# A change to a kernel

A Trainium2 kernel in Tile. Each change is traced through the code before it is run; then its result is given, and at the end why.

## The inputs

From the reference program:

~~~python
kernel_name = 'mk_cond_seq_d2_seqx_r4_2b03b8'
~~~

The reference program's inputs, by name, type and shape:

~~~text
x: float32 [32, 64, 512]
pos_BxS: int32 [32, 64]
cond_2048: float32 [32, 512]
L0_cond_ln1_w: float32 [512]
L0_cond_ln1_tw: float32 [512, 512]
L0_cond_ln2_w: float32 [512]
L0_cond_ln2_tw: float32 [512, 512]
L0_cond_Wq: float32 [512, 512]
L0_cond_Wk: float32 [64, 512]
L0_cond_Wv: float32 [64, 512]
L0_cond_Wo: float32 [512, 512]
L0_cond_Wg: float32 [2048, 512]
L0_cond_Wu: float32 [2048, 512]
L0_cond_Wd: float32 [512, 2048]
L1_cond_W_ada: float32 [1024, 512]
L1_cond_b_ada: float32 [1024]
L1_cond_Wq: float32 [512, 512]
L1_cond_Wkd: float32 [128, 512]
L1_cond_Wku: float32 [128, 128]
L1_cond_Wvu: float32 [128, 128]
L1_cond_Wo: float32 [512, 512]
~~~

## The kernel

This version passes the check below. Parts that the changes do not touch are left out, as marked.

~~~python
from contextlib import ExitStack
import numpy as np
import concourse.bass as bass
import concourse.tile as tile
from concourse import mybir
from concourse._compat import with_exitstack
from concourse.masks import make_identity
F32 = mybir.dt.float32
I32 = mybir.dt.int32
AF = mybir.ActivationFunctionType
ALU = mybir.AluOpType
AX = mybir.AxisListType
PSUM = bass.MemoryType.PSUM
P = 128
B, S, D = 32, 64, 512
T = B * S
KC = D // P
UT = 256
US = UT // S
NU = T // UT
HT = UT // 2
FF = 2048
NP = FF // P // 2
HD0, HALF0 = 64, 32
HD1, HALF1 = 32, 16
NKV1 = 4
LAT = 128
# ... lines 28 to 36 left out
TURN = (0.15911865234375, 3.628432750701904e-05, 6.4192136051133275e-09, 1.4247115856860781e-12)
ROUND = 12582912.0
WARM = 11
TWO_PI = float(np.nextafter(np.float32(2 * np.pi), np.float32(0)))
C_COND, C_VECS, C_CS1, C_MASK, C_FREQ = 0, KC * B, KC * B + 16, KC * B + 16 + 2 * S, KC * B + 20 + 2 * S
C_ALL = C_FREQ + 1
class Job:
    def __init__(self, pieces, total=1.0, rank=0):
        self.pieces, self.total, self.rank = pieces, total, rank
        self.done, self.ready = 0.0, 0.0
class Order:
    def __init__(self):
        self.now = 0.0
    def run(self, jobs, until=(), width=99):
        waiting = [j for j in jobs if j.rank > 0]
        live = [j for j in jobs if j.rank <= 0]
        while True:
            while waiting and sum(j.rank > 0 for j in live) < width:
                live.append(waiting.pop(0))
            if not live or (until and not any(j in live + waiting for j in until)):
                return live + waiting
            able = [j for j in live if j.ready <= self.now] or [min(live, key=lambda j: j.ready)]
            job = min(able, key=lambda j: (max(j.rank, 0), j.done / j.total))
            self.now = max(self.now, job.ready)
            got = next(job.pieces, None)
            if got is None:
                live.remove(job)
                continue
            cost, latency = got
            self.now += cost
            job.done += cost
            job.ready = self.now + latency
@with_exitstack
def two_blocks(ctx: ExitStack, tc: tile.TileContext, a: dict, out: bass.AP):
    nc = tc.nc
    const = ctx.enter_context(tc.tile_pool(name="const", bufs=1))
    wk = ctx.enter_context(tc.tile_pool(name="wk", bufs=2))
    dram = ctx.enter_context(tc.tile_pool(name="dram", bufs=1, space=bass.MemoryType.DRAM))
    psum = ctx.enter_context(tc.tile_pool(name="psum", bufs=2, space=PSUM))
    BANKS = {"at": 2, "gu": 2, "acc": 4}
    def bank(tag, name):
        return psum.tile([P, 512], F32, tag=tag, name=name, bufs=BANKS[tag])
    homes = {"now": ("at",), "n": 0}
    def abank(name):
        tags = homes["now"]
        homes["n"] += 1
        return bank(tags[homes["n"] % len(tags)], name)
    def fixed(tag, shape, dtype=F32):
        return const.tile(shape, dtype, tag=tag, name=tag)
    def work(tag, shape, name, bufs=2):
        return wk.tile(shape, F32, tag=tag, name=name, bufs=bufs)
    ident = fixed("ident", [P, P])
# ... lines 89 to 92 left out
    for _ in range(WARM):
        nc.tensor.matmul(idle[:, :P], ones, ones, start=True, stop=True)
    spread = fixed("spread", [P, US, P])
    nc.gpsimd.memset(spread, 0.0)
    for q in range(US):
        rows = slice(q * HALF0, (q + 1) * HALF0)
        block = ident[rows, rows].unsqueeze(1).to_broadcast([HALF0, 4, HALF0])
        nc.gpsimd.tensor_copy(spread[rows, q].rearrange("p (q f) -> p q f", f=HALF0), block)
    sign_of = fixed("sign_of", [P, 1])
    nc.vector.memset(sign_of[:64], 1.0)
    nc.vector.memset(sign_of[64:], -1.0)
    eps0 = fixed("eps0", [P, 1])
    nc.gpsimd.memset(eps0, EPS0)
    eps1 = fixed("eps1", [P, 1])
    nc.gpsimd.memset(eps1, EPS1)
    quarter = fixed("quarter", [P, 1])
    nc.gpsimd.memset(quarter, float(np.float32(np.pi / 2)))
    small = fixed("small", [P, C_ALL])
    nc.sync.dma_start(small, a["small"])
    condT = small[:, C_COND:C_VECS].rearrange("p (k b) -> p k b", b=B)
    vecs = small[:, C_VECS:C_CS1]
    cs1 = small[:, C_CS1:C_MASK].rearrange("p (w s) -> p w s", s=S)
    kmask = small[:, C_MASK:C_FREQ]
    freq = small[:, C_FREQ:C_ALL]
    kblk0 = [fixed(f"kblk0{i}", [P, US, 2, S]) for i in range(2)]
    vblk0 = [fixed(f"vblk0{i}", [P, US, 2, S]) for i in range(2)]
    vblk1 = [fixed(f"vblk1{i}", [P, US, 2, 2 * HD1]) for i in range(2)]
    s0a = fixed("s0a", [P, KC, B])
    s0b = fixed("s0b", [P, KC, B])
    s1 = fixed("s1", [P, KC, B])
    t1 = fixed("t1", [P, KC, B])
    angle = fixed("angle", [P, 2, NU * S])
    wqkv = fixed("wqkv", [P, KC, 640])
    wo0 = fixed("wo0", [P, KC, D])
    wq1 = fixed("wq1", [P, KC, D])
# ... lines 128 to 131 left out
    XB = 5
    def load_x(u):
        xt = work("x", [P, KC, UT], f"x_{u}", XB)
        nc.sync.dma_start(xt, a["x"][u])
        x_units[u] = xt
    MW = 4
    OF = {"P1": (4, "B11"), "P6": (1, "T2"), "P5": (0, "T1"), "P7": (2, "T3")}
    OF |= {"P2": (5, "B21"), "P3": (3, "B22"), "P4": (6, "T4")}
    kept = [dram.tile([P, 4, 2 * P], F32, tag=f"sums{i}", name=f"sums{i}") for i in range(3 * NP)]
# ... lines 141 to 146 left out
    def load_sets(upto):
        for n in range(len(sets), min(upto, len(sequence))):
            m, q = sequence[n]
            i = 3 * (q % NP) + m
            t = work("mw", [P, 7, 2 * P], f"set_{n}", MW)
            nc.sync.dma_start(t[:, 4:7], a["wmlp"][i][:, 0:3])
            if q < NP:
                odd[n] = work("a21", [P, 2 * P], f"a21_{n}", 2)
                nc.sync.dma_start(odd[n], a["wmlp"][i][:, 3])
            else:
                nc.sync.dma_start(t[:, 0:4], kept[i])
            sets[n] = t
    def combine(n):
        if n < len(sequence) and sequence[n][1] < NP:
            t, a21 = sets[n], odd[n]
            e = nc.gpsimd if n < 2 else nc.vector
            e.tensor_tensor(t[:, 0], a21, t[:, 6], ALU.add)
            e.tensor_tensor(t[:, 1], t[:, 0], t[:, 4], ALU.subtract)
            e.tensor_tensor(t[:, 2], t[:, 4], a21, ALU.subtract)
            nc.gpsimd.tensor_tensor(t[:, 3], t[:, 5], t[:, 1], ALU.subtract)
    def done_with(m, q):
        n = place[m, q]
        if q < NP:
            nc.sync.dma_start(kept[3 * (q % NP) + m], sets[n][:, 0:4])
        load_sets(n + 1 + MW)
    mods = []
    def load_mod(i):
        mods.append([])
        for j, tag in enumerate((("mw", "mw"), ("mw", "mw"), ("h2", "h2"), ("sq", "kb1"))[i]):
            bufs = {"mw": MW, "h2": 2}.get(tag, 1)
            t = work(tag, [P, KC, D // 2], f"mod_{i}_{j}", bufs)
            nc.sync.dma_start(t, a["mod"][i][:, :, j * 256 : (j + 1) * 256])
            mods[i] += [t[:, :, c * P : (c + 1) * P] for c in range(2)]
    load_mod(0)
    load_x(0)
    positions = []
    def load_positions(u0):
        t = work("pos", [P, 2 * S], f"pos_{u0}", 1).bitcast(I32)
        nc.sync.dma_start(t, a["pos"][:, u0 * S : (u0 + 2) * S])
        positions.append(t)
# ... lines 187 to 191 left out
    def modulation(i):
        dst = (s0a, s0b, s1, t1)[i]
        ps = abank(f"ps_mod{i}")
        for k in range(KC):
            for c in range(KC):
                nc.tensor.matmul(
                    ps[c * B : (c + 1) * B, :P],
                    condT[:, k, :],
                    mods[i][c][:, k, :],
                    start=(k == 0),
                    stop=(k == KC - 1),
                )
        rows = work("latT1", [P, UT], f"rows_{i}", 1)[:, :P]
        nc.vector.tensor_copy(rows, ps[:, :P])
        yield 1.2, 0.5
# ... lines 207 to 217 left out
    def angles(u0):
        cols = slice(u0 * S, (u0 + 2) * S)
        def some(tag, name, cols=512, bufs=2):
            return work(tag, [P, cols], f"{name}_{u0}", bufs)[:, : 2 * S]
        posi = positions.pop()
        posf, sign = some("u", "posf"), some("v", "sign")
        ang, lo, hi, prod = some("p0", "ang"), some("p0", "lo"), some("pT0", "hi", 512, 1), some("r0", "prod", UT, 1)
        acc, rnd = angle[:, 0, cols], angle[:, 1, cols]
        nc.vector.tensor_copy(posf, posi)
        nc.vector.tensor_scalar(sign, posf, 0.0, None, ALU.is_ge)
        nc.vector.tensor_scalar(sign, sign, 2.0, -1.0, ALU.mult, ALU.add)
        nc.vector.tensor_tensor(posf, posf, sign, ALU.mult)
        nc.vector.tensor_scalar(ang, posf, freq, None, ALU.mult)
        nc.vector.scalar_tensor_tensor(lo, ang, 4097.0, ang, ALU.mult, ALU.subtract)
        nc.vector.scalar_tensor_tensor(hi, ang, 4097.0, lo, ALU.mult, ALU.subtract)
        nc.vector.tensor_tensor(lo, ang, hi, ALU.subtract)
        def fraction(dst, src):
            nc.vector.tensor_scalar(rnd, src, ROUND, ROUND, ALU.add, ALU.subtract)
            nc.vector.tensor_tensor(dst, src, rnd, ALU.subtract)
        first = True
        for piece, turn in ((hi, 0), (hi, 1), (lo, 0), (hi, 2), (lo, 1)):
            nc.vector.tensor_scalar(prod, piece, TURN[turn], None, ALU.mult)
            if first:
                fraction(acc, prod)
                first = False
            else:
                fraction(prod, prod)
                nc.vector.tensor_tensor(acc, acc, prod, ALU.add)
        nc.vector.scalar_tensor_tensor(acc, lo, TURN[2], acc, ALU.mult, ALU.add)
        nc.vector.scalar_tensor_tensor(acc, ang, TURN[3], acc, ALU.mult, ALU.add)
        fraction(prod, acc)
        nc.vector.tensor_scalar(lo, prod, 0.25, None, ALU.add)
        fraction(hi, lo)
        nc.scalar.activation(acc, hi, AF.Sin, scale=TWO_PI)
        nc.scalar.activation(rnd, prod, AF.Sin, scale=TWO_PI)
        nc.vector.tensor_tensor(rnd, rnd, sign, ALU.mult)
        if u0 + 2 < NU:
            load_positions(u0 + 2)
    def first_angles(u):
        cols = slice(u * S, (u + 1) * S)
        big = work("hc", [P, 768], f"turns_{u}")
        prods = big[:, : 5 * S].rearrange("p (k c) -> p k c", c=S)
        rnds = big[:, 5 * S : 10 * S].rearrange("p (k c) -> p k c", c=S)
        posf, f = big[:, 10 * S : 11 * S], big[:, 11 * S :]
        few = work("u", [P, 512], f"few_{u}").rearrange("p (k c) -> p k c", c=S)
        ang, lo, hi, acc, size, sign, sine = (few[:, k] for k in range(7))
        nc.vector.tensor_copy(posf, positions[0][:, cols])
        nc.scalar.activation(ang, posf, AF.Abs, scale=freq)
        nc.vector.scalar_tensor_tensor(lo, ang, 4097.0, ang, ALU.mult, ALU.subtract)
        nc.vector.scalar_tensor_tensor(hi, ang, 4097.0, lo, ALU.mult, ALU.subtract)
        nc.vector.tensor_tensor(lo, ang, hi, ALU.subtract)
        nc.scalar.activation(sign, posf, AF.Sign)
        for k, (piece, turn) in enumerate(((hi, 0), (hi, 1), (hi, 2), (lo, 0), (lo, 1))):
            nc.scalar.mul(prods[:, k], piece, TURN[turn])
        nc.vector.tensor_scalar(rnds, prods, ROUND, ROUND, ALU.add, ALU.subtract)
        nc.vector.tensor_tensor(prods, prods, rnds, ALU.subtract)
        nc.vector.tensor_reduce(acc, prods.rearrange("p k c -> p c k"), AX.X, ALU.add)
        nc.vector.scalar_tensor_tensor(acc, lo, TURN[2], acc, ALU.mult, ALU.add)
        nc.vector.scalar_tensor_tensor(acc, ang, TURN[3], acc, ALU.mult, ALU.add)
        nc.vector.tensor_scalar(rnds[:, 0], acc, ROUND, ROUND, ALU.add, ALU.subtract)
        nc.vector.tensor_tensor(f, acc, rnds[:, 0], ALU.subtract)
        nc.scalar.activation(size, f, AF.Abs)
        nc.scalar.activation(angle[:, 0, cols], size, AF.Sin, scale=-TWO_PI, bias=quarter)
        nc.scalar.activation(sine, f, AF.Sin, scale=TWO_PI)
        nc.vector.tensor_tensor(angle[:, 1, cols], sine, sign, ALU.mult)
    def spread_out(ps, of):
        for b in range(US):
            nc.tensor.matmul(ps[..., b, :], spread[:, b], of, start=True, stop=True)
    def tables(u, r):
        ps = abank(f"tab_{u}").rearrange("p (i b s) -> p i b s", i=2, s=S)
        spread_out(ps, angle[:, :, u * S : (u + 1) * S])
        cs = work("cs", [P, 2, UT], f"cs_{u}", 1)
        cos, sin = cs[:, 0], cs[:, 1]
        ps = ps.rearrange("p i b s -> p i (b s)")
        nc.vector.tensor_tensor(cos, ps[:, 0], r, ALU.mult)
        nc.vector.scalar_tensor_tensor(sin, ps[:, 1], sign_of, r, ALU.mult, ALU.mult)
        return cos, sin
# ... lines 295 to 301 left out
        ps = abank(f"tab_{u}").rearrange("p (i b s) -> p i b s", i=2, s=S)
# ... lines 303 to 306 left out
        ps = ps.rearrange("p i b s -> p i (b s)")
# ... lines 308 to 312 left out
    def per_seq(s, u):
        return s[:, :, US * u : US * (u + 1)].unsqueeze(3).to_broadcast([P, KC, US, S])
    def by_seq(ap):
        return ap.rearrange("p c (b s) -> p c b s", s=S)
    def all_chunks(row):
        return row.unsqueeze(1).to_broadcast([P, KC, UT])
    RING = {"h": 2, "p": 2, "pT1": 2}
    def space(room, tag, columns, name):
        if tag in room:
            return room[tag].pop(0)[:, :columns]
        return work(tag + room["ring"], [P, columns], f"{name}", RING.get(tag, RING.get(tag + room["ring"], 1)))
    def tile4(room, tag, name):
        return space(room, tag, KC * UT, name).rearrange("p (c t) -> p c t", t=UT)
    def total_of(room, t, name):
        total = space(room, "tot", UT, f"tot_{name}")
        nc.gpsimd.tensor_tensor(t[:, 0:2], t[:, 0:2], t[:, 2:4], ALU.add)
        nc.gpsimd.tensor_tensor(total, t[:, 0], t[:, 1], ALU.add)
        return total
    def mean_of(parts, name):
        ps = abank(name)
        for k, part in enumerate(parts):
            nc.tensor.matmul(ps[:, :UT], ones, part, start=(k == 0), stop=(k == len(parts) - 1))
        return ps[:, :UT]
    def inverse_root(mean, eps, r):
        nc.scalar.activation(r, mean, AF.Sqrt, bias=eps)
        nc.vector.reciprocal(r, r)
    def root_by_quarters(parts, eps, r, name):
        ps = abank(name)
        for k, part in enumerate(parts):
            for b in range(US):
                nc.tensor.matmul(
                    ps[b * HALF0 : (b + 1) * HALF0, :S],
                    ones[:, :HALF0],
                    part[:, b * S : (b + 1) * S],
                    start=(k == 0),
                    stop=(k == len(parts) - 1),
                )
        inverse_root(ps[:, :S], eps, r)
    def root_row(parts, eps, room, name):
        r = space(room, "r", UT, f"r_{name}")[:, :S]
        root_by_quarters(parts, eps, r, f"qs_{name}")
        pr = abank(f"row_{name}")[:, :UT]
        spread_out(pr.rearrange("p (b s) -> p b s", s=S), r)
        return pr
    def rms(u, s, h, room, name):
        x = x_units[u]
        lean = "lean" in room
        sq = tile4(room, "h", f"sq_{name}") if lean else work("sq", [P, KC, UT], f"sq_{name}", 1)
# ... lines 361 to 379 left out
    def by_row(h, r):
        nc.vector.tensor_tensor(h, h, all_chunks(r), ALU.mult)
    def project(ps, w, cols, h):
        for k in range(KC):
            nc.tensor.matmul(ps, w[:, k, cols], h[:, k, :], start=(k == 0), stop=(k == KC - 1))
    def rotate(dst, src, cos, sin, shape, name):
        rows = dst.shape[0]
        half = rows // 2
        lo, hi = slice(0, half), slice(half, rows)
        u, v = (work(tag, [P, 512], f"{tag}_{name}") for tag in "uv")
        def cut(t, r):
            t = t[r, : shape[1] * shape[2]]
            return t.rearrange("p (c t) -> p c t", t=shape[2])
        every = slice(0, rows)
        nc.vector.tensor_tensor(cut(u, every), src[every], cos, ALU.mult)
        nc.vector.tensor_tensor(cut(v, lo), src[hi], sin[hi], ALU.mult)
        nc.vector.tensor_tensor(cut(v, hi), src[lo], sin[lo], ALU.mult)
        nc.gpsimd.tensor_tensor(dst, cut(u, every), cut(v, every), ALU.add)
    def softmax(sc, scale, name, p):
        heads = [P, 8, S]
        s3 = sc.rearrange("p (h k) -> p h k", k=S)
        mx = work("mx", [P, 8], f"mx_{name}", 2)
        nc.vector.tensor_reduce(mx, s3, AX.X, ALU.max)
        p3 = p.rearrange("p (h k) -> p h k", k=S)
        nc.vector.tensor_tensor(p3, s3, mx.unsqueeze(2).to_broadcast(heads), ALU.subtract)
        nc.scalar.activation(p, p, AF.Exp, scale=scale)
        sm = work("sm", [P, 8], f"sm_{name}", 2)
        nc.vector.tensor_reduce(sm, p3, AX.X, ALU.add)
        nc.vector.reciprocal(sm, sm)
        nc.gpsimd.tensor_tensor(p3, p3, sm.unsqueeze(2).to_broadcast(heads), ALU.mult)
        return p
    def turned(p, name, pT):
        pp = abank(f"pp_{name}").rearrange("p (c t) -> p c t", c=KC)
        for c in range(KC):
            nc.tensor.transpose(pp[:, c, :], p[:, c * P : (c + 1) * P], ident)
        nc.scalar.copy(pT, pp.rearrange("p c t -> p (c t)"))
        return pT
    def output(u, cT, w, name, last=False):
        x = x_units[u]
        for h in range(2):
            po = abank(f"po_{name}_{h}").rearrange("p (c t) -> p c t", c=2)
            for c in range(2):
                o = 2 * h + c
                project(po[:, c], w, slice(o * P, (o + 1) * P), cT)
            part = slice(2 * h, 2 * h + 2)
            nc.vector.tensor_tensor(x[:, part], x[:, part], po, ALU.add)
            yield 3.4, 2.0 * h
            if last:
                nc.sync.dma_start(out[u][:, part], x[:, part])
    mlp_in = {}
    def attention0(u, room, early=None, late=None):
        kb, vb = kblk0[u % 2], vblk0[u % 2]
        lean = "lean" in room
# ... lines 433 to 443 left out
        qT = tile4(room, "qT", f"qT0_{u}")
        def query(i):
            q = abank(f"q0_{u}_{i}").rearrange("p (c t) -> p c t", c=2)
            for c in range(2):
                project(q[:, c], wqkv, slice((2 * i + c) * P, (2 * i + c + 1) * P), h)
            two = [P, 2, UT]
            rotate(
                qT[:, 2 * i : 2 * i + 2],
                q,
                cos.unsqueeze(1).to_broadcast(two),
                sin.unsqueeze(1).to_broadcast(two),
                two,
                f"q0_{u}_{i}",
            )
        query(0)
        yield 3.4, 0.0
        kv = abank(f"kv0_{u}")
        project(kv[:, :UT], wqkv, slice(D, D + P), h)
        ku = work("u", [P, 512], f"ku_{u}")[:HD0, :UT]
        kw = work("v", [P, 512], f"kw_{u}")[:HD0, :UT]
        a_, b_ = slice(0, HALF0), slice(HALF0, HD0)
        nc.vector.tensor_tensor(ku, kv[:HD0, :UT], cos[:HD0], ALU.mult)
        nc.vector.tensor_tensor(kw[a_], kv[b_, :UT], sin[HD0 : HD0 + HALF0], ALU.mult)
        nc.vector.tensor_tensor(kw[b_], kv[a_, :UT], sin[a_], ALU.mult)
        vT = work("vT", [P, US, 2, S], f"vT_{u}", 1)
        twice = [HD0, US, 2, S]
        nc.vector.tensor_tensor(
            vT[HD0:],
            kv[HD0:, :UT].rearrange("p (b s) -> p b s", s=S).unsqueeze(2).to_broadcast(twice),
            r[HD0:].rearrange("p (b s) -> p b s", s=S).unsqueeze(2).to_broadcast(twice),
            ALU.mult,
        )
        if lean:
            nc.vector.tensor_tensor(ku, ku, kw, ALU.add)
        for i, part in enumerate((a_, b_)):
            for hh in range(2):
                to = slice((2 * i + hh) * HALF0, (2 * i + hh + 1) * HALF0)
                if lean:
                    nc.scalar.copy(kb[to, :, hh, :], ku[part].rearrange("p (b s) -> p b s", s=S))
                    continue
                ins = [t[part].rearrange("p (b s) -> p b s", s=S) for t in (ku, kw)]
                nc.vector.tensor_tensor(kb[to, :, hh, :], *ins, ALU.add)
        yield 1.7, 0.0
        query(1)
        yield 3.4, 0.0
# ... lines 489 to 491 left out
        for i in range(2):
            rows = slice(i * S, (i + 1) * S)
            nc.scalar.copy(vb[rows, :, i, :], vt[rows, :, :HD0])
        yield 0.3, 4.5
        ps = []
        for t in range(2):
            sc = abank(f"sc0_{u}_{t}")
            for c in range(KC):
                for b in range(2):
                    rows = slice(b * S, (b + 1) * S)
                    cols = slice((2 * t + b) * S, (2 * t + b + 1) * S)
                    nc.tensor.matmul(
                        sc[rows, c * P : (c + 1) * P],
                        qT[:, c, cols],
                        kb[:, 2 * t + b].rearrange("p h k -> p (h k)"),
                        start=True,
                        stop=True,
                    )
            ps.append(softmax(sc, HD0**-0.5, f"0_{u}_{t}", space(room, "p", 512, f"p0_{u}_{t}")))
            yield 1.0, (5.0 if "lean" in room else 7.0) * t
        cT = tile4(room, "h", f"cT0_{u}")
        for t in range(2):
            pT = turned(ps[t], f"0_{u}_{t}", space(room, "pT", 512, f"pT0_{u}_{t}")).rearrange("p (c t) -> p c t", c=KC)
            yield 0.5, 1.2
            cx = abank(f"cx0_{u}_{t}").rearrange("p (b c s) -> p b c s", b=2, c=KC)
            for b in range(2):
                nc.tensor.matmul(
# ... lines 519 to 544 left out
    def attention1(u, room):
        vb = room.get("vb", vblk1[u % 2])
        x = x_units[u]
        lean = "lean" in room
# ... lines 549 to 558 left out
        sq = tile4(room, "h", f"sq1_{u}") if lean else work("sq", [P, KC, UT], f"sq1_{u}", 1)
        for part in (slice(0, 2), slice(2, 4)) if lean else (slice(0, 4),):
# ... lines 561 to 572 left out
        for part in (slice(0, 2), slice(2, 4)) if lean else (slice(0, 4),):
# ... lines 574 to 583 left out
        qT = tile4(room, "qT", f"qT1_{u}")
        cos, sin = cs1[:, 0, :], cs1[:, 1, :]
        def query(i):
            q = abank(f"q1_{u}_{i}")
            for c in range(2):
                project(q[:, c * UT : (c + 1) * UT], wq1, slice((2 * i + c) * P, (2 * i + c + 1) * P), h)
            many = [P, 2 * US, S]
            rotate(
                qT[:, 2 * i : 2 * i + 2].rearrange("p c (b s) -> p (c b) s", s=S),
                q.rearrange("p (c s) -> p c s", s=S),
                cos.unsqueeze(1).to_broadcast(many),
                sin.unsqueeze(1).to_broadcast(many),
                many,
                f"q1_{u}_{i}",
            )
        query(0)
        yield 3.4, 0.0
        kv = abank(f"kv1_{u}")
# ... lines 602 to 613 left out
            few,
            f"k1_{u}",
        )
        kb = space(room, "kb", KC * UT, f"kb1_{u}").rearrange("p (b g s) -> p b g s", b=US, g=NKV1)
        wide = [P, US, NKV1, S]
        mask = kmask.unsqueeze(1).unsqueeze(3).to_broadcast(wide)
        nc.gpsimd.tensor_tensor(kb, kr.unsqueeze(2).to_broadcast(wide), mask, ALU.mult)
        for t in range(2):
            for b in range(2):
# ... lines 623 to 629 left out
        query(1)
        yield 3.4, 4.5
        cT = tile4(room, "h", f"cT1_{u}")
        def scores(t, h_):
            sc = abank(f"sc1_{u}_{t}_{h_}")
            for j in range(2):
                for b in range(2):
                    cols = slice((2 * t + b) * S, (2 * t + b + 1) * S)
                    nc.tensor.matmul(
                        sc[b * S : (b + 1) * S, j * 256 : (j + 1) * 256],
                        qT[:, 2 * h_ + j, cols],
                        kb[:, 2 * t + b].rearrange("p g k -> p (g k)"),
                        start=True,
                        stop=True,
                    )
            name = f"1_{u}_{t}_{h_}"
            return softmax(sc, HD1**-0.5, name, space(room, "p", 512, f"p{name}"))
        def context(t, ps):
            pTs = []
            for h_ in range(2):
                name = f"1_{u}_{t}_{h_}"
                pT = turned(ps[h_], name, space(room, "pT", 512, f"pT{name}"))
                pTs.append(pT.rearrange("p (j m t) -> p j m t", j=2, m=2))
                yield 0.5, 1.2 * h_
            cx = abank(f"cx1_{u}_{t}").rearrange("p (b c s) -> p b c s", b=2, c=KC)
            for h_ in range(2):
                for b in range(2):
                    for m in range(2):
                        nc.tensor.matmul(
                            cx[m * S : (m + 1) * S, b, 2 * h_ : 2 * h_ + 2, :],
                            vb[:, 2 * t + b, m, :],
                            pTs[h_][:, :, m, b * S : (b + 1) * S],
                            start=True,
                            stop=True,
                        )
            to = cT[:, :, t * P : (t + 1) * P].rearrange("p c (b s) -> p b c s", s=S)
            for b in range(2):
                nc.scalar.copy(to[:, b], cx[:, b])
            yield 1.0, 1.5 * t
        ps = []
        for t in range(2):
            for h_ in range(2):
                ps.append(scores(t, h_))
                yield 1.0, 0.0 if lean and not t else (5.0 if lean else 7.0) * h_
            if not lean:
                yield from context(t, ps[-2:])
        if lean:
            yield from context(0, ps[:2])
            yield from context(1, ps[2:])
        yield from output(u, cT, wo1, f"1_{u}", True)
    finished = set()
    acts = {}
    def product(ps, p, w, b, start=False, stop=False):
        slot, of = OF[p]
        for k in range(2):
            nc.tensor.matmul(
                ps, w[:, slot, k * P : (k + 1) * P], b[of][:, k], start=start and k == 0, stop=k == 1, skip_group_check=True
            )
# ... lines 688 to 690 left out
        ps = bank("gu", f"gu_{m}_{q}").rearrange("p (r t) -> p r t", t=HT)
# ... lines 692 to 702 left out
    def last_products(m, q, ps, u2, c):
        w, b = sets[place[m, q]], mlp_in[q // NP]
        for i, p in ((0, "P2"), (2, "P3"), (3, "P4")):
            product(ps[:, i], p, w, b, stop=p == "P4")
        nc.vector.tensor_tensor(
            c.rearrange("p (a b) t -> p a b t", b=2)[:, :, 1],
            ps[:, 2:4],
            u2.unsqueeze(1).to_broadcast([P, 2, HT]),
            ALU.add,
        )
        done_with(m, q)
    def gated(q, ps, c, gate):
        act = work("act", [P, 4, HT], f"act_{q}")
        nc.vector.tensor_tensor(act[:, 0], gate[:, 0], ps[:, 0], ALU.mult)
        nc.gpsimd.tensor_tensor(act[:, 1:4], gate[:, 1:4], c[:, 1:4], ALU.mult)
        td = work("td", [P, 4, HT], f"td_{q}")
        nc.gpsimd.tensor_tensor(td[:, 0:2], act[:, 1:3], act[:, 0:2], ALU.subtract)
        nc.gpsimd.tensor_tensor(td[:, 2], act[:, 2], td[:, 0], ALU.subtract)
        nc.gpsimd.tensor_tensor(td[:, 3], act[:, 3], td[:, 2], ALU.subtract)
        of = {"B11": act[:, 0], "B22": act[:, 2], "B21": act[:, 3]}
        acts[q] = of | {"T1": td[:, 0], "T3": td[:, 1], "T2": td[:, 2], "T4": td[:, 3]}
    SEVEN = ("P1", "P6", "P5", "P7", "P2", "P3", "P4")
    sums_of = {}
    def down(q):
        u = q // NP
        if q % NP == 0:
            banks = [bank("acc", f"down_{u}_{i}").rearrange("p (r c t) -> p r c t", r=2, t=HT) for i in range(4)]
            sums_of[u] = {p: banks[i // 2][:, i % 2] for i, p in enumerate(SEVEN)}
        w, b = sets[place[2, q]], acts[q]
        for i, p in enumerate(SEVEN):
            slot, of = OF[p]
            for c in range(2):
                nc.tensor.matmul(
                    sums_of[u][p][:, c],
                    w[:, slot, c * P : (c + 1) * P],
                    b[of],
                    start=q % NP == 0 and i % 2 == 0 and c == 0,
                    stop=q % NP == NP - 1 and (i % 2 == 1 or p == "P4") and c == 1,
                )
            if i == 3:
                yield 1.8, 0.0
        combine(place[2, q] + 2)
        done_with(2, q)
        if q % NP == NP - 1:
            x, s_ = x_units[u], sums_of[u]
            low, high = slice(0, HT), slice(HT, UT)
            x11, x12, x21, x22 = (x[:, r_, c_] for r_ in (slice(0, 2), slice(2, 4)) for c_ in (low, high))
            e, u2, w2 = (work("ev", [P, 2, HT], f"ev{i}_{u}", 3) for i in range(3))
            nc.scalar.copy(e, s_["P1"])
            nc.vector.tensor_tensor(u2, e, s_["P6"], ALU.add)
            nc.vector.tensor_tensor(w2, u2, s_["P5"], ALU.add)
            for to, own, more in (
                (x11, "P2", e), (x12, "P3", w2), (x22, "P7", w2), (x21, "P7", u2), (x21, "P4", None)
            ):
                nc.vector.tensor_tensor(to, to, s_[own], ALU.add)
                if more is not None:
                    nc.gpsimd.tensor_tensor(to, to, more, ALU.add)
            finished.add(u)
# ... lines 761 to 778 left out
    A0, A1, M = 27.0, 24.0, 74.0
    order = Order()
    def other_mods():
        for i in range(1, 4):
            yield from modulation(i)
            if i == 1:
                load_sets(MW)
    def early():
        first_angles(0)
        first_angles(1)
        positions.pop()
        load_positions(2)
        for z in (kblk0[0], vblk0[0], kblk0[1], vblk0[1], *vblk1):
            nc.gpsimd.memset(z, 0.0)
    def second(u, room=None):
        room = room or {"ring": "1"}
        while u not in finished:
            yield 0.0, 1.0
        yield from attention1(u, room)
        if u + XB < NU:
            load_x(u + XB)
    everywhere = ("at", "gu", "acc", "acc")
    homes["now"] = everywhere
    for _ in modulation(0):
# ... lines 803 to 805 left out
    load_mod(3)
    head = [
        Job(attention0(0, {"ring": "0", "lean": True}, early), A0, 1),
        Job(attention0(1, {"ring": "1", "lean": True}, late=lambda: angles(2)), A0, 2),
    ]
    others = Job(other_mods(), 5.4, 3)
    rest = order.run([*head, others], until=(head[0],))
    if others in rest:
# ... lines 814 to 823 left out
    def behind():
        for u in range(6):
            yield from second(u)
# ... lines 827 to 830 left out
        must = [now]
# ... lines 832 to 841 left out
    homes["now"] = everywhere
    def spare(tag, cols, name, bufs=2):
        return work(tag, [P, cols], f"own_{name}", bufs)
    nc.gpsimd.memset(vblk0[0], 0.0)
    two = [spare("h2", 1024, f"h2{i}") for i in range(2)]
    few = spare("cs", 512, "few", 1)
    sixth = {
        "ring": "0",
        "lean": True,
        "vb": vblk1[0],
        "p": [t[:, j * 512 : (j + 1) * 512] for t in two for j in range(2)],
        "latT": [few[:, :UT]],
        "kr": [few[:, UT:]],
        "kb": [spare("x", 1024, "kb6", XB)],
    }
    big = [spare("mw", 1792, f"mw{j}", MW) for j in range(4)]
    seventh = {
        "ring": "-",
# ... lines 860 to 864 left out
        "r": [big[0][:, 1536:]],
        "p": [spare(tag, 512, f"{tag}{i}") for tag in ("gate", "act") for i in range(2)],
        "pT": [big[1][:, 1024:1536], big[2][:, 1024:1536]] * 2,
        "qT": [big[2][:, :1024]],
        "kb": [big[3][:, :1024]],
    }
    last = down(NU * NP - 1)
    tail = [Job(second(6 + i, room), A1, 2 + i) for i, room in enumerate((sixth, seventh))]
    order.run([*rest, Job(last, 3.0, 1), *tail])
def _lay(w):
    return np.ascontiguousarray(w.T.reshape(-1, P, w.shape[0]).transpose(1, 0, 2))
def _quarters(w, down):
    if down:
        q = w.reshape(2, 2 * P, 2, NP, P).transpose(3, 4, 0, 2, 1)
    else:
        q = w.reshape(2, NP, P, 2, 2, P).transpose(1, 5, 0, 3, 4, 2)
    return q.reshape(NP, P, 4, 2 * P)[:, :, [0, 1, 3, 2]]
def _column(v):
    return v.reshape(-1, P).T
def kernel(**inputs):
    import concourse.bacc as bacc
    from concourse.bass_utils import run_bass_kernel_spmd as run
    i = {k: np.asarray(v) for k, v in inputs.items()}
    wq0 = i["L0_cond_Wq"].reshape(4, 2, 2, HALF0, D).transpose(0, 2, 1, 3, 4).reshape(D, D)
    wq1 = i["L1_cond_Wq"].reshape(NKV1, 4, 2, HALF1, D).transpose(1, 2, 0, 3, 4).reshape(D, D)
    wku = i["L1_cond_Wku"].reshape(NKV1, 2, HALF1, LAT).transpose(1, 0, 2, 3).reshape(P, LAT)
    wo1 = i["L1_cond_Wo"].reshape(D, NKV1, 4, HD1).transpose(0, 2, 1, 3).reshape(D, D)
    f1 = 1.0 / 10000.0 ** (np.arange(0, HD1, 2) / HD1)
    e1 = f1[np.arange(P) % HALF1][:, None] * np.arange(S)[None, :]
    sign = np.where(np.arange(P) < 64, 1.0, -1.0)[:, None]
    cs1 = np.concatenate([np.cos(e1), sign * np.sin(e1)], 1).astype(np.float32)
    mask = (np.arange(P)[:, None] % 64 // HALF1 == np.arange(NKV1)).astype(np.float32)
    freq = np.tile(np.array(INV_FREQ0, np.float32), 4)[:, None]
    lay_mod = np.concatenate([_lay(i[k]) for k in ("L0_cond_ln1_tw", "L0_cond_ln2_tw", "L1_cond_W_ada")], 2)
    by_unit = i["x"].reshape(NU, UT, KC, P).transpose(0, 3, 2, 1)
    arrays = {
        "x": np.ascontiguousarray(by_unit),
        "pos": np.repeat(i["pos_BxS"].reshape(NU, US, S).transpose(1, 0, 2).reshape(US, 1, NU * S), HALF0, 1).reshape(P, NU * S),
        "small": np.concatenate(
            [
# ... lines 905 to 908 left out
                cs1,
                mask,
                freq,
            ],
            1,
        ),
        "mod": np.ascontiguousarray(lay_mod.reshape(P, KC, 4, D).transpose(2, 0, 1, 3)),
        "wqkv": _lay(np.concatenate([wq0, i["L0_cond_Wk"], i["L0_cond_Wv"]], 0)),
        "wo0": _lay(i["L0_cond_Wo"]),
        "wmlp": np.stack(
            [_quarters(i[k], k == "L0_cond_Wd") for k in ("L0_cond_Wg", "L0_cond_Wu", "L0_cond_Wd")], 1
        ).reshape(3 * NP, P, 4, 2 * P),
# ... lines 921 to 927 left out
    aps = {
        k: nc.dram_tensor(f"in_{k}", v.shape, mybir.dt.from_np(v.dtype), kind="ExternalInput").ap()
        for k, v in arrays.items()
    }
    out = nc.dram_tensor("out_x", (NU, P, KC, UT), F32, kind="ExternalOutput").ap()
# ... lines 933 to 937 left out
~~~

## The check

Each version is built for the chip and then run in the instruction-level simulator with its race detector on. The run must end, and the outputs must be finite and agree with the reference within bounds. A version can fail by a data race, a semaphore race, a deadlock, NaN or inf, wrong values, a read of memory that it has not written, or a refusal by the build. The simulator fills memory that was never written with NaN and refuses most reads of bytes that still belong to an earlier tile. Tile gives a tile its slot at its first write; tiles of one tag take their slots in the order in which the code first writes them, while other ready work may be reordered; a deadlock over slots is found when the kernel is built. The race detector takes semaphore waits and drains, with what follows from them, as order. Queue order serves between TensorE's matmuls and transposes, except in the row-tile case below; on another engine it does not order a compute instruction's write after an earlier compute instruction's read, whatever the distance. It also counts as data races, when nothing orders them, two engines on one PSUM bank and 32-partition quadrant, reads included; two matmuls from different row tiles of one tiling mode into one bank and quadrant; and two Pool instructions in which different Q7 cores both read or both write the same 16 partitions, the cores being counted from each operand's start partition. A wait on an engine's compute instruction covers its earlier compute instructions. Most reads of SBUF or PSUM bytes last written under another tensor's name are refused, padding included.

## Change 1, to the kernel above

~~~diff
--- before.py
+++ after.py
@@ -38,8 +38,9 @@
 ROUND = 12582912.0
 WARM = 11
 TWO_PI = float(np.nextafter(np.float32(2 * np.pi), np.float32(0)))
-C_COND, C_VECS, C_CS1, C_MASK, C_FREQ = 0, KC * B, KC * B + 16, KC * B + 16 + 2 * S, KC * B + 20 + 2 * S
-C_ALL = C_FREQ + 1
+C_COND, C_VECS, C_CS1, C_MASK, C_FREQ = 0, KC * B, KC * B + 16, KC * B + 16 + 2 * S, KC * B + 18 + 2 * S
+C_SIGN, C_ALL = C_FREQ + 1, C_FREQ + 2
+OTHER = [(i + HALF1) % 32 for i in range(32)]
 class Job:
     def __init__(self, pieces, total=1.0, rank=0):
         self.pieces, self.total, self.rank = pieces, total, rank
@@ -96,11 +97,10 @@
     nc.gpsimd.memset(spread, 0.0)
     for q in range(US):
         rows = slice(q * HALF0, (q + 1) * HALF0)
-        block = ident[rows, rows].unsqueeze(1).to_broadcast([HALF0, 4, HALF0])
-        nc.gpsimd.tensor_copy(spread[rows, q].rearrange("p (q f) -> p q f", f=HALF0), block)
-    sign_of = fixed("sign_of", [P, 1])
-    nc.vector.memset(sign_of[:64], 1.0)
-    nc.vector.memset(sign_of[64:], -1.0)
+        for i in range(2):
+            block = ident[rows, rows][:, i * HALF1 : (i + 1) * HALF1].unsqueeze(1).unsqueeze(1)
+            to = spread[rows, q].rearrange("p (r a h f) -> p r a h f", r=2, a=2, h=2)[:, :, i]
+            nc.gpsimd.tensor_copy(to, block.to_broadcast([HALF0, 2, 2, HALF1]))
     eps0 = fixed("eps0", [P, 1])
     nc.gpsimd.memset(eps0, EPS0)
     eps1 = fixed("eps1", [P, 1])
@@ -113,8 +113,9 @@
     vecs = small[:, C_VECS:C_CS1]
     cs1 = small[:, C_CS1:C_MASK].rearrange("p (w s) -> p w s", s=S)
     kmask = small[:, C_MASK:C_FREQ]
-    freq = small[:, C_FREQ:C_ALL]
-    kblk0 = [fixed(f"kblk0{i}", [P, US, 2, S]) for i in range(2)]
+    freq = small[:, C_FREQ:C_SIGN]
+    sign_of = small[:, C_SIGN:C_ALL]
+    kblk0 = [fixed(f"kblk0{i}", [P, US, S]) for i in range(2)]
     vblk0 = [fixed(f"vblk0{i}", [P, US, 2, S]) for i in range(2)]
     vblk1 = [fixed(f"vblk1{i}", [P, US, 2, 2 * HD1]) for i in range(2)]
     s0a = fixed("s0a", [P, KC, B])
@@ -172,7 +173,7 @@
     mods = []
     def load_mod(i):
         mods.append([])
-        for j, tag in enumerate((("mw", "mw"), ("mw", "mw"), ("h2", "h2"), ("sq", "kb1"))[i]):
+        for j, tag in enumerate((("mw", "mw"), ("mw", "mw"), ("h2", "h2"), ("sq", "pw"))[i]):
             bufs = {"mw": MW, "h2": 2}.get(tag, 1)
             t = work(tag, [P, KC, D // 2], f"mod_{i}_{j}", bufs)
             nc.sync.dma_start(t, a["mod"][i][:, :, j * 256 : (j + 1) * 256])
@@ -221,7 +222,9 @@
             return work(tag, [P, cols], f"{name}_{u0}", bufs)[:, : 2 * S]
         posi = positions.pop()
         posf, sign = some("u", "posf"), some("v", "sign")
-        ang, lo, hi, prod = some("p0", "ang"), some("p0", "lo"), some("pT0", "hi", 512, 1), some("r0", "prod", UT, 1)
+        both = work("p0", [P, 2, 512], f"ang_lo_{u0}", 1)
+        ang, lo = both[:, 0, : 2 * S], both[:, 1, : 2 * S]
+        hi, prod = some("pT0", "hi", 512, 1), some("r0", "prod", UT, 1)
         acc, rnd = angle[:, 0, cols], angle[:, 1, cols]
         nc.vector.tensor_copy(posf, posi)
         nc.vector.tensor_scalar(sign, posf, 0.0, None, ALU.is_ge)
@@ -316,7 +319,7 @@
         return ap.rearrange("p c (b s) -> p c b s", s=S)
     def all_chunks(row):
         return row.unsqueeze(1).to_broadcast([P, KC, UT])
-    RING = {"h": 2, "p": 2, "pT1": 2}
+    RING = {"h": 2, "p1": 2, "pT1": 2}
     def space(room, tag, columns, name):
         if tag in room:
             return room[tag].pop(0)[:, :columns]
@@ -383,31 +386,25 @@
         for k in range(KC):
             nc.tensor.matmul(ps, w[:, k, cols], h[:, k, :], start=(k == 0), stop=(k == KC - 1))
     def rotate(dst, src, cos, sin, shape, name):
-        rows = dst.shape[0]
-        half = rows // 2
-        lo, hi = slice(0, half), slice(half, rows)
-        u, v = (work(tag, [P, 512], f"{tag}_{name}") for tag in "uv")
-        def cut(t, r):
-            t = t[r, : shape[1] * shape[2]]
-            return t.rearrange("p (c t) -> p c t", t=shape[2])
-        every = slice(0, rows)
-        nc.vector.tensor_tensor(cut(u, every), src[every], cos, ALU.mult)
-        nc.vector.tensor_tensor(cut(v, lo), src[hi], sin[hi], ALU.mult)
-        nc.vector.tensor_tensor(cut(v, hi), src[lo], sin[lo], ALU.mult)
-        nc.gpsimd.tensor_tensor(dst, cut(u, every), cut(v, every), ALU.add)
-    def softmax(sc, scale, name, p):
+        u, v = (
+            work(tag, [P, 512], f"{tag}_{name}")[:, : shape[1] * shape[2]].rearrange("p (c t) -> p c t", t=shape[2])
+            for tag in "uv"
+        )
+        nc.vector.tensor_tensor(v, src, sin, ALU.mult)
+        nc.vector.tensor_tensor(u, src, cos, ALU.mult)
+        nc.vector.stream_shuffle(v, v, OTHER)
+        nc.gpsimd.tensor_tensor(dst, u, v, ALU.add)
+    def softmax(sc, scale, name, p3):
         heads = [P, 8, S]
         s3 = sc.rearrange("p (h k) -> p h k", k=S)
         mx = work("mx", [P, 8], f"mx_{name}", 2)
         nc.vector.tensor_reduce(mx, s3, AX.X, ALU.max)
-        p3 = p.rearrange("p (h k) -> p h k", k=S)
         nc.vector.tensor_tensor(p3, s3, mx.unsqueeze(2).to_broadcast(heads), ALU.subtract)
-        nc.scalar.activation(p, p, AF.Exp, scale=scale)
+        nc.scalar.activation(p3, p3, AF.Exp, scale=scale)
         sm = work("sm", [P, 8], f"sm_{name}", 2)
         nc.vector.tensor_reduce(sm, p3, AX.X, ALU.add)
         nc.vector.reciprocal(sm, sm)
         nc.gpsimd.tensor_tensor(p3, p3, sm.unsqueeze(2).to_broadcast(heads), ALU.mult)
-        return p
     def turned(p, name, pT):
         pp = abank(f"pp_{name}").rearrange("p (c t) -> p c t", c=KC)
         for c in range(KC):
@@ -461,10 +458,9 @@
         project(kv[:, :UT], wqkv, slice(D, D + P), h)
         ku = work("u", [P, 512], f"ku_{u}")[:HD0, :UT]
         kw = work("v", [P, 512], f"kw_{u}")[:HD0, :UT]
-        a_, b_ = slice(0, HALF0), slice(HALF0, HD0)
+        nc.vector.tensor_tensor(kw, kv[:HD0, :UT], sin[:HD0], ALU.mult)
         nc.vector.tensor_tensor(ku, kv[:HD0, :UT], cos[:HD0], ALU.mult)
-        nc.vector.tensor_tensor(kw[a_], kv[b_, :UT], sin[HD0 : HD0 + HALF0], ALU.mult)
-        nc.vector.tensor_tensor(kw[b_], kv[a_, :UT], sin[a_], ALU.mult)
+        nc.vector.stream_shuffle(kw, kw, OTHER)
         vT = work("vT", [P, US, 2, S], f"vT_{u}", 1)
         twice = [HD0, US, 2, S]
         nc.vector.tensor_tensor(
@@ -473,16 +469,9 @@
             r[HD0:].rearrange("p (b s) -> p b s", s=S).unsqueeze(2).to_broadcast(twice),
             ALU.mult,
         )
-        if lean:
-            nc.vector.tensor_tensor(ku, ku, kw, ALU.add)
-        for i, part in enumerate((a_, b_)):
-            for hh in range(2):
-                to = slice((2 * i + hh) * HALF0, (2 * i + hh + 1) * HALF0)
-                if lean:
-                    nc.scalar.copy(kb[to, :, hh, :], ku[part].rearrange("p (b s) -> p b s", s=S))
-                    continue
-                ins = [t[part].rearrange("p (b s) -> p b s", s=S) for t in (ku, kw)]
-                nc.vector.tensor_tensor(kb[to, :, hh, :], *ins, ALU.add)
+        ku, kw = (t.rearrange("p (b s) -> p b s", s=S) for t in (ku, kw))
+        nc.vector.tensor_tensor(kb[:HD0], ku, kw, ALU.add)
+        nc.scalar.copy(kb[HD0:], kb[:HD0])
         yield 1.7, 0.0
         query(1)
         yield 3.4, 0.0
@@ -493,25 +482,29 @@
             rows = slice(i * S, (i + 1) * S)
             nc.scalar.copy(vb[rows, :, i, :], vt[rows, :, :HD0])
         yield 0.3, 4.5
-        ps = []
+        p = space(room, "p", 1024, f"p0_{u}").rearrange("p (c r k) -> p c r k", r=2, k=S)
+        banks = [abank(f"sc0_{u}_{r}") for r in range(2)]
         for t in range(2):
-            sc = abank(f"sc0_{u}_{t}")
             for c in range(KC):
+                n = KC * t + c
                 for b in range(2):
-                    rows = slice(b * S, (b + 1) * S)
                     cols = slice((2 * t + b) * S, (2 * t + b + 1) * S)
-                    nc.tensor.matmul(
-                        sc[rows, c * P : (c + 1) * P],
-                        qT[:, c, cols],
-                        kb[:, 2 * t + b].rearrange("p h k -> p (h k)"),
-                        start=True,
-                        stop=True,
-                    )
-            ps.append(softmax(sc, HD0**-0.5, f"0_{u}_{t}", space(room, "p", 512, f"p0_{u}_{t}")))
-            yield 1.0, (5.0 if "lean" in room else 7.0) * t
+                    for r, sc in enumerate(banks):
+                        of = slice(r * HD0, (r + 1) * HD0)
+                        nc.tensor.matmul(
+                            sc[b * S : (b + 1) * S, n * S : (n + 1) * S],
+                            qT[of, c, cols],
+                            kb[of, 2 * t + b],
+                            start=True,
+                            stop=True,
+                        )
+        for r, sc in enumerate(banks):
+            softmax(sc, HD0**-0.5, f"0_{u}_{r}", p[:, :, r])
+        yield 1.1, 6.0 if lean else 9.0
+        p = p.rearrange("p (t c) r k -> p t (c r k)", t=2)
         cT = tile4(room, "h", f"cT0_{u}")
         for t in range(2):
-            pT = turned(ps[t], f"0_{u}_{t}", space(room, "pT", 512, f"pT0_{u}_{t}")).rearrange("p (c t) -> p c t", c=KC)
+            pT = turned(p[:, t], f"0_{u}_{t}", space(room, "pT", 512, f"pT0_{u}_{t}")).rearrange("p (c t) -> p c t", c=KC)
             yield 0.5, 1.2
             cx = abank(f"cx0_{u}_{t}").rearrange("p (b c s) -> p b c s", b=2, c=KC)
             for b in range(2):
@@ -614,8 +607,8 @@
             few,
             f"k1_{u}",
         )
-        kb = space(room, "kb", KC * UT, f"kb1_{u}").rearrange("p (b g s) -> p b g s", b=US, g=NKV1)
-        wide = [P, US, NKV1, S]
+        kb = space(room, "kb", 2 * UT, f"kb1_{u}").rearrange("p (b g s) -> p b g s", b=US, g=2)
+        wide = [P, US, 2, S]
         mask = kmask.unsqueeze(1).unsqueeze(3).to_broadcast(wide)
         nc.gpsimd.tensor_tensor(kb, kr.unsqueeze(2).to_broadcast(wide), mask, ALU.mult)
         for t in range(2):
@@ -630,52 +623,56 @@
         query(1)
         yield 3.4, 4.5
         cT = tile4(room, "h", f"cT1_{u}")
-        def scores(t, h_):
-            sc = abank(f"sc1_{u}_{t}_{h_}")
-            for j in range(2):
+        def scores(t):
+            banks = [abank(f"sc1_{u}_{t}_{m}") for m in range(2)]
+            for j in range(4):
                 for b in range(2):
                     cols = slice((2 * t + b) * S, (2 * t + b + 1) * S)
+                    for m, sc in enumerate(banks):
+                        of = slice(m * 64, (m + 1) * 64)
+                        nc.tensor.matmul(
+                            sc[b * S : (b + 1) * S, j * P : (j + 1) * P],
+                            qT[of, j, cols],
+                            kb[of, 2 * t + b].rearrange("p g k -> p (g k)"),
+                            start=True,
+                            stop=True,
+                        )
+            ps = []
+            for m, sc in enumerate(banks):
+                name = f"1_{u}_{t}_{m}"
+                ps.append(space(room, "p", 512, f"p{name}"))
+                softmax(sc, HD1**-0.5, name, ps[-1].rearrange("p (h k) -> p h k", k=S))
+            return ps
+        def context(t, ps):
+            pTs = []
+            for m in range(2):
+                name = f"1_{u}_{t}_{m}"
+                pT = turned(ps[m], name, space(room, "pT", 512, f"pT{name}"))
+                pTs.append(pT.rearrange("p (j t) -> p j t", j=4))
+                yield 0.5, 1.2 * m
+            cx = abank(f"cx1_{u}_{t}").rearrange("p (b c s) -> p b c s", b=2, c=KC)
+            for b in range(2):
+                for m in range(2):
                     nc.tensor.matmul(
-                        sc[b * S : (b + 1) * S, j * 256 : (j + 1) * 256],
-                        qT[:, 2 * h_ + j, cols],
-                        kb[:, 2 * t + b].rearrange("p g k -> p (g k)"),
+                        cx[m * S : (m + 1) * S, b],
+                        vb[:, 2 * t + b, m, :],
+                        pTs[m][:, :, b * S : (b + 1) * S],
                         start=True,
                         stop=True,
                     )
-            name = f"1_{u}_{t}_{h_}"
-            return softmax(sc, HD1**-0.5, name, space(room, "p", 512, f"p{name}"))
-        def context(t, ps):
-            pTs = []
-            for h_ in range(2):
-                name = f"1_{u}_{t}_{h_}"
-                pT = turned(ps[h_], name, space(room, "pT", 512, f"pT{name}"))
-                pTs.append(pT.rearrange("p (j m t) -> p j m t", j=2, m=2))
-                yield 0.5, 1.2 * h_
-            cx = abank(f"cx1_{u}_{t}").rearrange("p (b c s) -> p b c s", b=2, c=KC)
-            for h_ in range(2):
-                for b in range(2):
-                    for m in range(2):
-                        nc.tensor.matmul(
-                            cx[m * S : (m + 1) * S, b, 2 * h_ : 2 * h_ + 2, :],
-                            vb[:, 2 * t + b, m, :],
-                            pTs[h_][:, :, m, b * S : (b + 1) * S],
-                            start=True,
-                            stop=True,
-                        )
             to = cT[:, :, t * P : (t + 1) * P].rearrange("p c (b s) -> p b c s", s=S)
             for b in range(2):
                 nc.scalar.copy(to[:, b], cx[:, b])
             yield 1.0, 1.5 * t
         ps = []
         for t in range(2):
-            for h_ in range(2):
-                ps.append(scores(t, h_))
-                yield 1.0, 0.0 if lean and not t else (5.0 if lean else 7.0) * h_
+            ps.append(scores(t))
+            yield 0.9, (0.0, 6.0)[t] if lean else 9.0
             if not lean:
-                yield from context(t, ps[-2:])
+                yield from context(t, ps[t])
         if lean:
-            yield from context(0, ps[:2])
-            yield from context(1, ps[2:])
+            yield from context(0, ps[0])
+            yield from context(1, ps[1])
         yield from output(u, cT, wo1, f"1_{u}", True)
     finished = set()
     acts = {}
@@ -788,7 +785,7 @@
         first_angles(1)
         positions.pop()
         load_positions(2)
-        for z in (kblk0[0], vblk0[0], kblk0[1], vblk0[1], *vblk1):
+        for z in (*vblk0, *vblk1):
             nc.gpsimd.memset(z, 0.0)
     def second(u, room=None):
         room = room or {"ring": "1"}
@@ -806,7 +803,7 @@
     load_mod(3)
     head = [
         Job(attention0(0, {"ring": "0", "lean": True}, early), A0, 1),
-        Job(attention0(1, {"ring": "1", "lean": True}, late=lambda: angles(2)), A0, 2),
+        Job(attention0(1, {"ring": "1", "lean": True, "p": [work("pw", [P, 1024], "p0_1", 1)]}, late=lambda: angles(2)), A0, 2),
     ]
     others = Job(other_mods(), 5.4, 3)
     rest = order.run([*head, others], until=(head[0],))
@@ -885,15 +882,16 @@
     import concourse.bacc as bacc
     from concourse.bass_utils import run_bass_kernel_spmd as run
     i = {k: np.asarray(v) for k, v in inputs.items()}
-    wq0 = i["L0_cond_Wq"].reshape(4, 2, 2, HALF0, D).transpose(0, 2, 1, 3, 4).reshape(D, D)
-    wq1 = i["L1_cond_Wq"].reshape(NKV1, 4, 2, HALF1, D).transpose(1, 2, 0, 3, 4).reshape(D, D)
-    wku = i["L1_cond_Wku"].reshape(NKV1, 2, HALF1, LAT).transpose(1, 0, 2, 3).reshape(P, LAT)
+    wq0 = i["L0_cond_Wq"].reshape(8, 2, 2, HALF1, D).transpose(0, 2, 1, 3, 4).reshape(D, D)
+    wk0 = i["L0_cond_Wk"].reshape(2, 2, HALF1, D).transpose(1, 0, 2, 3).reshape(HD0, D)
+    wq1 = i["L1_cond_Wq"].reshape(NKV1, 4, HD1, D).transpose(1, 0, 2, 3).reshape(D, D)
+    wku = i["L1_cond_Wku"]
     wo1 = i["L1_cond_Wo"].reshape(D, NKV1, 4, HD1).transpose(0, 2, 1, 3).reshape(D, D)
     f1 = 1.0 / 10000.0 ** (np.arange(0, HD1, 2) / HD1)
     e1 = f1[np.arange(P) % HALF1][:, None] * np.arange(S)[None, :]
-    sign = np.where(np.arange(P) < 64, 1.0, -1.0)[:, None]
+    sign = np.where(np.arange(P) % 32 < HALF1, 1.0, -1.0)[:, None].astype(np.float32)
     cs1 = np.concatenate([np.cos(e1), sign * np.sin(e1)], 1).astype(np.float32)
-    mask = (np.arange(P)[:, None] % 64 // HALF1 == np.arange(NKV1)).astype(np.float32)
+    mask = (np.arange(P)[:, None] % 64 // HD1 == np.arange(2)).astype(np.float32)
     freq = np.tile(np.array(INV_FREQ0, np.float32), 4)[:, None]
     lay_mod = np.concatenate([_lay(i[k]) for k in ("L0_cond_ln1_tw", "L0_cond_ln2_tw", "L1_cond_W_ada")], 2)
     by_unit = i["x"].reshape(NU, UT, KC, P).transpose(0, 3, 2, 1)
@@ -909,11 +907,12 @@
                 cs1,
                 mask,
                 freq,
+                sign,
             ],
             1,
         ),
         "mod": np.ascontiguousarray(lay_mod.reshape(P, KC, 4, D).transpose(2, 0, 1, 3)),
-        "wqkv": _lay(np.concatenate([wq0, i["L0_cond_Wk"], i["L0_cond_Wv"]], 0)),
+        "wqkv": _lay(np.concatenate([wq0, wk0, i["L0_cond_Wv"]], 0)),
         "wo0": _lay(i["L0_cond_Wo"]),
         "wmlp": np.stack(
             [_quarters(i[k], k == "L0_cond_Wd") for k in ("L0_cond_Wg", "L0_cond_Wu", "L0_cond_Wd")], 1
~~~

### Trace

1. Hunks in order.
- Constants: the mask narrows to 2 columns, `C_SIGN` is added, and `OTHER` is a 32-entry swap by 16.
- `spread`: two copies per block; the `sign_of` tile becomes a column of `small`.
- `kblk0`: `[P, US, S]`.
- `load_mod`: the last half moves from tag `kb1` to `pw`.
- `angles`: one `p0` tile holds `ang` and `lo`.
- `RING`: `p` becomes `p1`.
- `rotate` and the layer 0 key: multiply, then `stream_shuffle`.
- `softmax`: takes `p3`.
- Layer 0 scores: K=64 row tiles, two banks.
- Layer 1: `kb` halves, `scores(t)` uses two banks, and the `context` loops change.
- `early`: no memset of `kblk0`.
- Head job 1: `p` comes from `pw`.
- Host: weight order, signs and mask.

2. Columns of `small`: KC*B = 128, vecs end at 144, cs1 ends at 272, the mask ends at 274, freq is 274 and sign is 275, so `C_ALL` = 276. The host concatenates `cs1`, `mask` (2), `freq`, `sign` in that order. The DMA writes the sign bytes under `small` itself, so no unwritten read arises.

3. Does `spread` match the new weights? Output partition r*64+a*32+h*16+f takes frequency a*16+f. `wq0` as (8,2,2,16) transposed (0,2,1,3) gives head, a, half, f: the same order, with two heads per 128-row chunk. `wk0` gives a, half, f for its 64 rows. The copies are `[32,2,2,16]`, three free dims. Both copies of one block start at the same partition and write disjoint columns, so they use the same cores. The match holds.

4. Is the rotation sign right? For low rows `v` = lo*sin, for high rows -hi*sin. `OTHER` swaps 16 with 16, so low receives -hi*sin and high receives lo*sin; adding `u` gives the usual rotation. The shuffle stays within each 32-partition quadrant, and 64 rows are two whole quadrants. Inputs to each Vector instruction start in the same quadrant. Values are right.

5. Layer 0 key: `nc.vector.tensor_tensor(kb[:HD0], ku, kw, ALU.add)` then `nc.scalar.copy(kb[HD0:], kb[:HD0])` writes all 128 partitions before the scores read `kb[of]`. Removing its zero memset leaves no gap in the printed readers.

6. Two row tiles in one bank? r=0 reads partitions 0..63 and writes `banks[0]`; r=1 reads 64..127 and writes `banks[1]`. These are two live tiles, hence two banks. First trip n=0 writes columns 0..63, middle n=4 writes 256..319, last n=7 writes 448..511. The Trainium skill's PSUM page faults different row tiles in one bank and quadrant; separate banks avoid that. Reuse of a bank waits for the softmax that evacuates it. With only `at` in `homes["now"]`, both slots are taken together, but no yield separates allocation and evacuation, so no third bank is wanted in between.

7. Layout of `p` in layer 0: `[P, 8, 2, 64]`, with softmax r writing `p[:, :, r]`. Both halves are written before `p[:, t]` as (c r k) is transposed. Rows of chunk c are (r, k), as the unchanged value block needs.

8. Layer 1 indices: `wq1` gives chunk j, then kv head, then 32 dims; `wku` is native. Bank m uses kv heads 2m and 2m+1; the mask `p % 64 // 32` separates them into two 64-column blocks, filling j*128+g*64+k. The transposed chunk j has rows (g, k), matching `vb[:, 2*t+b, m, :]`. `cx` keeps partition m*64 and chunk j, which `wo1` expects.

9. Space: `pw` adds 4 KiB per partition; `kb1` shrinks from 4 to 2 KiB, the two `kblk0` from 2 to 1 KiB each. `p0` stays at 4 KiB (one of 1024 instead of two of 512). Net growth is about zero.

10. Tag `pw`: `mod_3_1` is written by `load_mod(3)` before the head runs; `p0_1` follows. Its slot needs the matmuls of `modulation(3)`. Those depend on `condT`, `mods` and a bank, not on `p0_1`, and eight banks rotate. The exact interleaving depends on lines left out; no cycle appears in the printed ones.

11. Tag `p0`: `ang` and `lo` formerly took both slots of two; now they take the single slot. In both forms all of an earlier `p0` must be released first, so that dependency gains nothing new.

12. Tag `pT` in `context`: which rooms have how many slots? Ring "1" has `"pT1": 2`. `seventh` supplies two slices, listed twice for four uses. `sixth` has `"ring": "0"` and no `pT` entry; `RING.get("pT", RING.get("pT0", 1))` gives 1. So in unit 6, `pTs[0]` and `pTs[1]` share one slot of `pT0`, and the second copy in `turned` waits for every reader of the first.

13. Who reads `pTs[0]`? The old loop was `for h_ ... for b ... for m`, so all four readers of `pTs[0]` preceded the first reader of `pTs[1]`. These matmuls could run while the second copy waited. The new loop is `for b in range(2): for m in range(2):`, giving (b0,m0) on `pTs[0]`, (b0,m1) on `pTs[1]`, (b1,m0) on `pTs[0]`, (b1,m1) on `pTs[1]`.

14. Can (b1,m0) run before (b0,m1)? They write disjoint parts of `cx`: partitions 0..63 with b=1 and partitions 64..127 with b=0. By bytes alone they are independent, and a free scheduler could hoist the third matmul. But all four write one PSUM tile in one bank, where dependencies are kept per bank and two TensorE writes are held to queue order. With that order kept: the release of `pTs[0]` needs (b1,m0), which follows (b0,m1), which needs `pTs[1]`, which needs the slot of `pTs[0]`. That is a closed cycle. It occurs at unit 6, t=0, and the build detects it.

15. Does anything else offer a second slot? `spare` adds none for `pT0`, and `sixth` is printed whole. The cycle is absent in units 0 to 5 (two slots) and 7 (two slices).

16. Remaining: `sixth` and `seventh` each give four `p` pieces for four uses, and `kb` of 1024 is sliced to 512, so both fit.

17. Forecast: values, banks and reads check out. The heaviest fault is the one-slot `pT0` in the sixth room with interleaved readers; it would be met at build time, before any simulation. The doubt is whether the order of matmuls on one bank binds the scheduler; if it does not, the version would likely pass.

Verdict before the run: it deadlocks (chance of passing: 36 in 100).

### Result

The version deadlocked.

~~~text
DeadlockException: Deadlock detected!
Tile pT1_6_0_1_9019 (needed by I-9025, InstTensorCopy from kernel.py::412) is waiting for a slot of tag 'pT0' of pool 'wk' (bufs=1); all of that tag's slots are held by pT1_6_0_0_9012.
If the tiles on a line above must be live at the same time, raise bufs= for their tag or give some of them another tag.
  line 932, in kernel: with tile.TileContext(nc) as tc:
~~~

## Trying a fix

Steps 12 to 14 found it: the message's `pT1_6_0_1_9019` is `pTs[1]` at unit 6, t=0; `pT1_6_0_0_9012` is `pTs[0]`, holding the one `pT0` slot. A repair must put both `pTs[0]` readers first; that needs no extra space.

~~~diff
--- before.py
+++ after.py
@@ -652,6 +652,6 @@
                 yield 0.5, 1.2 * m
             cx = abank(f"cx1_{u}_{t}").rearrange("p (b c s) -> p b c s", b=2, c=KC)
-            for b in range(2):
-                for m in range(2):
+            for m in range(2):
+                for b in range(2):
                     nc.tensor.matmul(
                         cx[m * S : (m + 1) * S, b],
~~~

With `m` outside, both `pTs[0]` matmuls precede the first one on `pTs[1]`, so the single slot comes free without it. Each matmul starts and stops its own disjoint part of `cx`, so values stay. Slot counts and space do not change. The risk is a second fault hidden behind the build failure: a bank cycle in the tail, or a race around the shuffles or row tiles. The code read shows none, so a pass is favoured. Chance of passing: 79 in 100.

The patched version passed the check.

The run confirms that putting both `pTs[0]` readers first removes the deadlock, and that no second fault shows in this check; nothing was run on a chip. The patch cures the fault and keeps the whole change. It gives up the alternation of output halves between neighbouring matmuls, and the second copy still waits for the first tile's readers. The reordering is not the only possible repair, as the word "must" above would have it: a second `pT` buffer in `sixth`, such as the unused half of `kb6` beside the present one, would also break the cycle.

## Why change 1 failed

The deciding rule is Tile's release rule: a slot comes free only after every accessor of its tile. The matmuls on one PSUM tile keep TensorE's queue order, so a reader written behind another waits for it, though their bytes are disjoint. Before the change the outer `for h_ in range(2)` protected these lines: it finished with the first tile before touching the second, so the same single slot sufficed.

On a chip. The build stops while the instructions are being ordered, so no program exists and nothing reaches a chip.

The trace in hindsight. Steps 12 to 14 decided it, and they hold. Recounted: `C_ALL` 276; `pw` adds 4 KiB against 2 from `kb1` and 1 from each `kblk0`; four `p` pieces in each tail room.

The doubt in steps 14 and 17, whether queue order on one bank binds the scheduler, is settled in effect: no hoisting rescued the failing build, and swapping the two loops alone let the patched version pass. Neither message says which edge held the third matmul. Step 10 rested partly on left-out lines; the patched version keeps `pw` as it was and passes. The values, banks and reads that the trace approved also held in that run.

To carry over. When a loop nest is reordered so that reads of two tiles of one tag alternate, count that tag's slots in every room that reaches the loop, the fallback in `RING.get` included; with one slot, and where the reads are held in their written order, as these matmuls into one PSUM tile are, the last reader of the first tile must come before the first reader of the second.
